# A change to a kernel

A Trainium2 kernel in raw Bass. Each change is traced through the code before it is run; then its result is given, and at the end why.

## The inputs

From the reference program:

~~~python
kernel_name = 'mk_conv_attn_hybrid_d2_conv_nchw384_r2_3d1904'
~~~

The reference program's inputs, by name, type and shape:

~~~text
x: float32 [16, 192, 32, 32]
L0_conv_ln_g: float32 [192, 32, 32]
L0_conv_ln_b: float32 [192, 32, 32]
L0_conv_wq_p: float32 [8, 24, 24]
L0_conv_bq_p: float32 [8, 24]
L0_conv_wq_d: float32 [192, 1, 3, 3]
L0_conv_bq_d: float32 [192]
L0_conv_wk_p: float32 [8, 24, 24]
L0_conv_bk_p: float32 [8, 24]
L0_conv_wk_d: float32 [192, 1, 3, 3]
L0_conv_bk_d: float32 [192]
L0_conv_wv_p: float32 [8, 24, 24]
L0_conv_bv_p: float32 [8, 24]
L0_conv_wv_d: float32 [192, 1, 3, 3]
L0_conv_bv_d: float32 [192]
L0_conv_alpha: float32 [8]
L0_conv_w_f: float32 [192, 192]
L0_conv_b_f: float32 [192]
L1_attn_W_qkv: float32 [576, 192]
L1_attn_W_proj: float32 [192, 192]
L1_attn_b_proj: float32 [192]
L1_ffn_gate_w: float32 [192, 4]
L1_ffn_gate_b: float32 [4]
L1_ffn_w1: float32 [4, 192, 768]
L1_ffn_b1: float32 [4, 768]
L1_ffn_w2: float32 [4, 768, 192]
L1_ffn_b2: float32 [4, 192]
~~~

## The kernel

This version passes the check below. Parts that the changes do not touch are left out, as marked.

~~~python
from contextlib import ExitStack
import concourse.bass as bass
from concourse import mybir
F32 = mybir.dt.float32
F32R = mybir.dt.float32r
BF16 = mybir.dt.bfloat16
I32 = mybir.dt.int32
U32 = mybir.dt.uint32
ALU = mybir.AluOpType
ACT = mybir.ActivationFunctionType
AX = mybir.AxisListType.X
NEG = -3.0e38
P = 128
BANK = 512
def hybrid_block_kernel(nc, x, ln_g, ln_b, conv_w, conv_bias_row, conv_taps, conv_bias, alpha_rows, w_f_t, b_f,
                        w_qkv_a, w_qkv_b, w_proj, w_proj_t, b_proj, gate_w_a, gate_w_b, gate_b, w1_a, w1_b, b1_t,
                        w2, b2, out):
    B, C, SH, SW = x.shape
# ... lines 19 to 25 left out
    XP = 1160
    SL = SH * PW
    TAPS = [3 * dy + dx for dy in range(3) for dx in range(3)]
    SHIFT = [PW * dy + dx for dy in range(3) for dx in range(3)]
    STACKS = [TAPS[:5], TAPS[5:]]
    KROWS = [(HC + 1) * len(s) for s in STACKS]
    H, D = 6, C // 6
    PAIR_GROUPS = 3
    SCALE = float(D) ** -0.5
    E = gate_w_a.shape[1]
    HID = w1_a.shape[1] // E
    J = HID // P
    CB = C - P
    CE = C + E
    QC = N // BANK
    TPC = BANK // P
    PAIRS = NH // 2
    W = 32
    ROUNDS = [(kind, n) for f in range(2) for kind, n in (("pair", 2 * f), ("pair", 2 * f + 1), ("values", f))]
    NR = len(ROUNDS)
    assert (N, C, CB, QC, HC * NH) == (1024, 192, 64, 2, C) and KROWS[0] <= P
# ... lines 47 to 52 stand in the diff
    EARLY = 5
    FRONT = EARLY + E
    FRONT_COL = NBLK + 1
    TABLE = FRONT_COL + 2 * FRONT
    scratch = nc.dram_tensor("padded_scratch", [C, XP], F32, kind="Internal").ap()
    inside_taps = nc.dram_tensor("inside_taps", [len(TAPS), SL], F32, kind="Internal").ap()
    routed = nc.dram_tensor("routed_rows", [NBLK * BANK, C], F32, kind="Internal").ap()
    answers = nc.dram_tensor("expert_rows", [NBLK * BANK, C], F32, kind="Internal").ap()
    zero_rows = nc.dram_tensor("zero_rows", [BANK, C], F32, kind="Internal").ap()
    tokens = nc.dram_tensor("token_rows", [B, P, NC, C], F32, kind="Internal").ap()
    with ExitStack() as ctx:
        base = (nc.sbuf_base + 31) // 32 * 32
        place = [0]
        def at(name, shape, dt, offset):
            return nc.alloc_sbuf_tensor_at(name, shape, dt, offset=base + offset)
        def size(shape, dt):
            n = 1
            for s in shape[1:]:
                n *= s
            return (n * (2 if dt == BF16 else 4) + 31) // 32 * 32
        def sb(name, shape, dt=F32):
            t = at(name, shape, dt, place[0])
            place[0] += size(shape, dt)
            return t
        def sb_split(name, shape):
            hi = sb(name + "_hi", shape, F32R)
            src = at(name + "_src", shape, F32, place[0])
# ... lines 80 to 88 left out
        assert 2 * PAIRS * RING + 2 * 4 * 2 * N <= place[0]
# ... lines 90 to 92 left out
        U = place[0]
# ... lines 94 to 97 left out
        assert TAB + size([1, TABLE], I32) <= place[0]
# ... lines 99 to 116 left out
        earlier = sb("earlier", [P, P])
        ones128 = sb("ones128", [P, P])
        before = sb("before", [P, E, E])
# ... lines 120 to 142 left out
        xn = at("xn", [HALF, 2, N], F32, place[0])
        v_sb = at("v_sb", [P, NC, C], F32, place[0])
        norm_sb = at("norm_sb", [P, 2 * P], F32, place[0] + 4 * NC * C)
        aT = at("aT", [P, 2 * P], F32, place[0] + 4 * NC * C + 4 * 2 * P)
        place[0] += 4 * 2 * N
        book_at = place[0]
        xpad = sb("xpad", [HALF, 2, XP])
        TP = slice(HALF, HALF + 1)
# ... lines 151 to 162 left out
        assert booked[0] <= place[0]
        R_T = place[0]
# ... lines 165 to 169 left out
        R = place[0]
        K = 1024
        QS = at("QS", [P, 2, H, BANK], F32R, R)
        qkt = at("qkt", [P, NC, PAIRS, P], F32, R)
        xhat = [at(f"xhat{j}", [P, TPC, 2 * P], F32, R + (68, 12)[j] * K) for j in range(2)]
        xhat2_at = [at("xhat2_0", [P, NC, C], F32, R + 16 * K)]
        routed_at = [R + 48 * K]
# ... lines 177 to 186 left out
        assert routed_at[0] <= R + 52 * K
        attn_t = at("attn_t", [2 * W, 2, P], F32, R + 22 * K)
        KS = at("KS", [P, H, N], F32R, R + 24 * K)
        qk_pair = [at(f"qk_pair{s}", [P, N], F32, R_T + 4 * K * s) for s in range(2)]
        QKh = at("QKh", [P, 3, N], F32R, R + 48 * K)
        QKl = at("QKl", [P, 3, N], F32R, R + 60 * K)
        vp = at("vp", [P, 2, N], F32, R + 54 * K)
        PT = [at(f"PT{h}", [P, NC, P], F32, R + (48 + 4 * h) * K) for h in range(H)]
        A_END = R + 72 * K
        assert base + A_END <= nc.sbuf_usable_end, (base + A_END, nc.sbuf_usable_end)
        wp_src = [at(f"wp_src{i}", [P, C], F32, R + 65 * K + 768 * i) for i in range(4)]
        bp_src = at("bp_src", [P, 2], F32, R + 69 * K)
        bp_row = at("bp_row", [P, 2, P], F32, R + 70 * K)
        bpb = at("bpb", [P, C], F32, R + 71 * K)
        wtap = [at(f"wtap{s}", [P, NH, CM], F32, R + 54 * K + 3 * K * s) for s in range(2)]
        mask_wide = at("mask_wide", [P, P], F32, R + 68 * K)
        inside = at("inside", [1, XP], F32, R + 60 * K)
        gw_bc = at("gate_w_bc", [P, C, E], F32, R + 51 * K)
        gtmp = at("gate_products", [P, E, C], F32, R_T + 8 * K)
        zeros = at("zeros", [P, TPC * C], F32, R + 48 * K)
        place[0] = TAB + size([1, TABLE], I32)
        bcur = [sb(f"bcur{n}", [P, BL]) for n in range(2)]
        cur = [sb(f"cur{n}", [P, 4 * W1L], F32R) for n in range(2)]
        assert place[0] <= book_end
        place[0] = book_end
        xgt = [sb(f"xgt{n}", [P, TPC, 2 * P]) for n in range(3)]
        X0 = [sb(f"X0_hi{n}", [P, BANK], F32R) for n in range(2)]
        X1 = [sb(f"X1_{n}", [P, BANK], F32R) for n in range(2)]
# ... lines 215 to 232 stand in the diff
            return ps[:, b * BANK:(b + n) * BANK]
        def sem(name):
            return ctx.enter_context(nc.semaphore(name))
        def sems(text):
            return map(sem, text.split())
        conv_ps, qkT_ps, logit_ps, attnT_ps, mix_ps, y_ps = sems("conv_ps qkT_ps logit_ps attnT_ps mix_ps y_ps")
        lnT_ps, qk_ps, v_ps, s_ps, pT_ps, pv_ps, norm_ps, o_ps, stat_ps, count_ps = sems(
            "lnT_ps qk_ps v_ps s_ps pT_ps pv_ps norm_ps o_ps stat_ps count_ps")
        conv_sb, e_sb, mix_sb, T_hi, qk_hi, v_done, exp_sb, PT_act, norm_cp, gexp_sb = sems(
            "conv_sb e_sb mix_sb T_hi qk_hi v_done exp_sb PT_act norm_cp gexp_sb")
        chain, qkT_sb, qkT_sb2, lm_sb, attn_sb, attnT_sb, y_sb, veps, xhat_sb, T_lo, qk_lo, mx_sb, PT_dve, linv_sb, at_sb, o_sb = sems(
            "chain qkT_sb qkT_sb2 lm_sb attn_sb attnT_sb y_sb veps xhat_sb T_lo qk_lo mx_sb PT_dve linv_sb at_sb o_sb")
        xtwice_sb = sem("xtwice_sb")
        veps2, xhat2_sb, gsub, rowsum_sb, count_sb, slot_sb, table_sb = sems(
            "veps2 xhat2_sb gsub rowsum_sb count_sb slot_sb table_sb")
        xstat, img_veps, xg_sb, xn_sb, xn_flat, wide_sb, rstd_sb, rstd2_sb, tb_sb, img_rstd = sems(
            "xstat img_veps xg_sb xn_sb xn_flat wide_sb rstd_sb rstd2_sb tb_sb img_rstd")
        ring_ld = [sem(f"ring_ld{p}") for p in range(PAIRS)]
        WAVES = [(0, 2 * P), (2 * P, BANK), (BANK, N)]
        key_ld = [[sem(f"key_ld{w}_{j}") for j in range(2)] for w in range(3)]
# ... lines 253 to 255 left out
        w_ld = {k: sem("w_ld_" + k) for k in "conv small proj qkv ln mask gate zero w1a w1b w2 bias".split()}
# ... lines 257 to 261 left out
        bcur_sb, xT_ps, xT_hi, xT_lo, up_ps, gelu_sb, lo_sb, down_ps, acc_ps, y_acc, yrow_sb = sems(
            "bcur_sb xT_ps xT_hi xT_lo up_ps gelu_sb lo_sb down_ps acc_ps y_acc yrow_sb")
# ... lines 264 to 291 left out
        def load_pairs(sp, i, h):
            sp.wait_ge(scr_w[h], 16 * (i + 1))
            for p in (2 * h, 2 * h + 1):
                for s, taps in enumerate(STACKS):
                    for j, tap in enumerate(taps):
# ... lines 297 to 302 left out
        def load_keys(queue, w, j, r, part):
            cols = slice(*WAVES[w])
            queue.dma_start(KS[D * r:D * (r + 1), j:H:2, cols].bitcast(F32),
                            part[64 + D * j:64 + D * (j + 1), :, cols].bitcast(F32)).then_inc(key_ld[w][j], 16)
        def load_queries(queue, w, j, r, part):
            cols, half = slice(*WAVES[w]), WAVES[w][0] // BANK
            inside_half = slice(WAVES[w][0] - BANK * half, WAVES[w][1] - BANK * half)
            queue.dma_start(QS[D * r:D * (r + 1), half, j:H:2, inside_half].bitcast(F32),
                            part[D * j:D * (j + 1), :, cols].bitcast(F32)).then_inc(query_ld[w][j], 16)
# ... lines 312 to 348 left out
        class Passage:
            def __init__(self, with_image):
                self.pieces, self.of, self.stat = [], [[] for _ in SOFT], {}
                taken = {"act": 0, "dve": 0}
                for n, (qc, h) in enumerate(SOFT):
# ... lines 354 to 386 left out
        UNITS = [(i, c) for i in range(B) for c in range(QC)]
# ... lines 388 to 392 left out
        def weights_of(r):
            return cur_early if r % 2 and r < EARLY else cur[r % 2]
        UNIT_OF = {finish_block(u): u for u in range(len(UNITS))}
        def acc_bank(r, tt):
            return 2 + (TPC * r + tt) % 5
        def wait_down(eng, n):
            if n % J == J - 1:
                eng.wait_ge(acc_ps, 2 * (n // J + 1))
            else:
                eng.wait_ge(down_ps, (J - 1) * (n // J) + n % J + 1)
        LATE = 7
        LATE_USES = []
        for r in range(-1, NBLK):
# ... lines 406 to 409 left out
            if r in UNIT_OF:
                LATE_USES += [("out", UNIT_OF[r], 0), ("out", UNIT_OF[r], 1)]
        LATE_USES += [("out", u, part) for u in range(len(UNITS)) if finish_block(u) >= NBLK for part in range(2)]
        @block.sync
        def _(sp):
# ... lines 415 to 422 left out
            for p in range(PAIRS):
                for s, taps in enumerate(STACKS):
# ... lines 425 to 432 left out
            sp.dma_start(gw_bc[:, P:C, :], gate_w_b[0:CB, :].partition_broadcast(P)).then_inc(w_ld["gate"], 16)
# ... lines 434 to 437 left out
            sp.dma_start(ident_g[P - HALF:HALF, HALF:HALF + E], gate_w_b[0:CB, :]).then_inc(w_ld["gate"], 16)
# ... lines 439 to 445 left out
            for i in range(B):
# ... lines 447 to 458 left out
                for j in range(2):
                    for r, part in enumerate((QKh, QKh, QKl)):
                        load_keys(sp, 1, j, r, part)
                for j in range(2):
                    for r, part in enumerate((QKh, QKl, QKh)):
                        load_queries(sp, 1, j, r, part)
                sp.wait_ge(qk_lo, NQ * (i + 1))
                for j in range(2):
                    for r, part in enumerate((QKh, QKh, QKl)):
                        load_keys(sp, 2, j, r, part)
# ... lines 469 to 471 left out
                for j in range(2):
                    for r, part in enumerate((QKh, QKl, QKh)):
                        load_queries(sp, 2, j, r, part)
# ... lines 475 to 480 left out
                else:
                    for n, part in enumerate((w1_a, w1_b)):
                        sp.dma_start(w_raw[:, :, (2 * n + 1) * W1L:(2 * n + 2) * W1L],
                                     part.rearrange("p (e f) -> p e f", e=E)).then_inc(w_ld["w1" + "ab"[n]], 16)
                    for e in range(E):
                        sp.dma_start(w_raw[:, e, 4 * W1L:WL].rearrange("p (j r c) -> p j r c", r=2, c=C)[:, :, 1, :],
                                     w2[:, J * e:J * (e + 1), :]).then_inc(w_ld["w2"], 16)
                    sp.dma_start(wb_all[:, :, 0:J], b1_t.rearrange("p (e j) -> p e j", e=E)).then_inc(w_ld["bias"], 16)
                    sp.dma_start(wb_all[:, :, J:BL], b2.partition_broadcast(P)).then_inc(w_ld["bias"], 16)
# ... lines 490 to 495 left out
            def load_weights(r):
                expert = sp.value_load(tab[0:1, expert_col(r):expert_col(r) + 1], min_val=0, max_val=E - 1)
                if r >= 2:
                    sp.wait_ge(up_ps, J * (r - 1))
                sp.dma_start(weights_of(r)[:, :].bitcast(F32), w_all[:, bass.ds(expert, 1), 0:4 * W1L].rearrange("p e f -> p (e f)").bitcast(F32)
                             ).then_inc(cur_ld[r % 2], 16)
            def load_block(r):
                if r >= 3:
                    sp.wait_ge(xT_ps, 2 * (r - 2))
                rows = block_rows_of(routed, r).rearrange("(p k) c -> p k c", k=TPC)
                sp.dma_start(xgt[r % 3][:, :, 0:C], rows).then_inc(xgt_ld[r % 3], 16)
                sp.dma_start(xgt[r % 3][:, :, C:2 * P], rows[:, :, P:C]).then_inc(xgt_ld[r % 3], 16)
# ... lines 508 to 537 left out
            for r in range(NBLK):
# ... lines 539 to 543 left out
                if r + 1 in UNIT_OF:
                    load_tokens(UNIT_OF[r + 1])
                if r:
                    store_block(r - 1)
                if r - 1 in UNIT_OF:
                    store_output(UNIT_OF[r - 1])
# ... lines 550 to 565 left out
        def _(pool):
# ... lines 567 to 624 left out
            def token_rstd(i, j):
                pool.wait_ge(veps, 2 * i + j + 1)
                ch = slice(TPC * j, TPC * (j + 1))
                g.tensor_tensor(rstd[:, 1, ch], rstd[:, 0, ch], minus_half[:, 0:TPC], ALU.pow).then_inc(rstd_sb, 1)
            def token_rstd2(i, j):
                pool.wait_ge(veps2, 2 * i + j + 1)
                ch = slice(TPC * j, TPC * (j + 1))
# ... lines 632 to 647 left out
            def split_first(e, n):
                split_weights(w_all[:, e, 2 * n * W1L:(2 * n + 1) * W1L],
                              w_all[:, e, (2 * n + 1) * W1L:(2 * n + 2) * W1L],
                              w_raw[:, e, (2 * n + 1) * W1L:(2 * n + 2) * W1L])
            def split_second(e):
                both, raw = (w[:, e, 4 * W1L:WL].rearrange("p (j r c) -> p j r c", r=2, c=C) for w in (w_all, w_raw))
# ... lines 654 to 681 left out
            def output_bias(i, j):
                ch = slice(TPC * j, TPC * (j + 1))
# ... lines 684 to 718 left out
            def copy_biases(r):
                expert = pool.value_load(tab[0:1, expert_col(r):expert_col(r) + 1], min_val=0, max_val=E - 1)
                if r >= 2:
                    pool.wait_ge(yrow_sb, 2 * (r - 1))
                g.tensor_copy(bcur[r % 2][:, :], wb_all[:, bass.ds(expert, 1), :].rearrange("p e f -> p (e f)")
# ... lines 724 to 738 left out
            pool.wait_ge(w_ld["bias"], 32)
# ... lines 740 to 751 left out
            for r in range(EARLY - 1, NBLK):
                if r + 1 < NBLK:
                    copy_biases(r + 1)
                if r + 2 in UNIT_OF:
                    fetch(UNIT_OF[r + 2])
# ... lines 757 to 760 left out
        def _(dve):
# ... lines 762 to 790 left out
            def shift(i, h):
# ... lines 792 to 798 left out
                rows = lambda a: a.rearrange("p (a b) -> p a b", b=SW)
                v.scalar_tensor_tensor(out=interior(h), in0=rows(x_sb[:, h, :]), scalar=img[:, 5:6],
                                       in1=rows(lnb[:, h, :]), op0=ALU.mult, op1=ALU.add).then_inc(xn_sb, 1)
# ... lines 802 to 820 left out
            for k, rows in enumerate((P, CB)):
                v.tensor_copy(bp_row[0:rows, k, :], bp_src[0:rows, k:k + 1].to_broadcast([rows, P])
# ... lines 823 to 834 left out
            def gate_columns(of, rows):
                link(v.tensor_tensor(gtmp[0:rows, :, :], of[:, 0:C].unsqueeze(1).to_broadcast([rows, E, C]),
                                     gw_bc[0:rows, :, :].rearrange("p c e -> p e c"), ALU.mult))
                link(v.tensor_reduce(of[:, C:CE], gtmp[0:rows, :, :], AX, ALU.add))
# ... lines 839 to 876 left out
            def token_stats(i, k, done, count, mv, veps_of, signal):
# ... lines 878 to 882 left out
                if k % TPC == TPC - 1:
                    link(v.bn_aggr(mv[:, k, :], tstat[:, k, :]))
                    ch = slice(k - TPC + 1, k + 1)
# ... lines 886 to 895 left out
            def low_channels(i, j):
                cols = slice(BANK * j, BANK * (j + 1))
# ... lines 898 to 1033 left out
            def slots(i):
                cols = slice(NC * i, NC * (i + 1))
# ... lines 1036 to 1042 left out
            def shares(i):
                cols = slice(NC * i, NC * (i + 1))
# ... lines 1045 to 1063 left out
            def front_table():
                places = order_r[TP, 0:FRONT]
                across = lambda a: a.unsqueeze(1).to_broadcast([1, FRONT, FRONT])
                down = lambda a: a.unsqueeze(2).to_broadcast([1, FRONT, FRONT])
# ... lines 1068 to 1072 left out
                link(v.tensor_tensor(at_place[TP, :, :], across(front_key[TP, :]), down(front_key[TP, :]), ALU.is_lt))
                link(v.tensor_reduce(front_rank[TP, :], at_place[TP, :, :], AX, ALU.add))
                for n, of in enumerate((tab_f[TP, 0:FRONT], places)):
                    link(v.tensor_tensor(at_place[TP, :, :], across(front_rank[TP, :]), down(places), ALU.is_equal))
# ... lines 1077 to 1103 left out
            for i in range(B):
# ... lines 1105 to 1178 left out
                for n, (qc, h) in enumerate(SOFT):
# ... lines 1180 to 1187 left out
                        second_normed(i, 0)
                for stage in range(H):
                    query_chunk(NC - 1, stage)
            def late_route(n):
                if n == 0:
                    second_normed(B - 1, 1)
                if n == 1:
                    routing(B - 1)
                if n == 3:
                    row_ranks(B - 1)
                if n == 5:
                    open_blocks(B - 1)
                if n == 7:
                    block_rows(B - 1)
                    slots(B - 1)
                if n == 9:
                    gate_weights(B - 1)
                if n == 11:
                    block_table(B - 1)
                    finish_table()
                if n == 13:
# ... lines 1209 to 1218 stand in the diff
                else:
                    v.tensor_tensor(X1[r % 2][64:P, :], bank(LATE)[64:P, :], X1[r % 2][64:P, :].bitcast(F32),
                                    ALU.subtract).then_inc(xT_lo, 1)
            def answer(r, pair):
                dve.wait_ge(acc_ps, 2 * r + pair + 1)
                if pair == 0:
                    dve.wait_ge(bcur_sb, r + 1)
                    if r >= 2:
                        dve.wait_ge(yrow_st[r % 2], 16 * (r // 2))
                for tt in (2 * pair, 2 * pair + 1):
                    v.tensor_tensor(y_sb2[r % 2][:, tt, :], bank(acc_bank(r, tt))[:, 0:C], bcur[r % 2][:, J:BL],
                                    ALU.add).then_inc(y_acc, 1)
                for tt in (2 * pair, 2 * pair + 1):
                    dve.wait_ge(y_acc, TPC * r + tt + 1)
                    ins = v.tensor_tensor(y_sb2[r % 2][:, tt, :], bank(acc_bank(r, tt))[:, C:2 * C],
                                          y_sb2[r % 2][:, tt, :], ALU.add)
                ins.then_inc(yrow_sb, 1)
            def combine(u, kk, a):
                i, c = UNITS[u]
                col = NC * i + TPC * c + kk
                if (kk, a) == (0, 0):
                    dve.wait_ge(tt_ld[u % 2], 16 * (u // 2 + 1))
                    dve.wait_ge(got_ld[u % 2], 16 * 2 * TPC * (u // 2 + 1))
                if a:
                    dve.wait_ge(comb, 2 * TPC * u + kk + 1)
                v.scalar_tensor_tensor(out=tt_sb[u % 2][:, kk, :], in0=got[u % 2][:, kk, a, :],
                                       scalar=share[:, a, col:col + 1], in1=tt_sb[u % 2][:, kk, :],
                                       op0=ALU.mult, op1=ALU.add).then_inc(comb, 1)
            TERMS = [(kk, a) for a in range(2) for kk in range(TPC)]
            low_x(0, 0)
            gating(B - 1)
# ... lines 1250 to 1263 stand in the diff
                if j in (1, 2, 3) and r in UNIT_OF:
                    for kk, a in TERMS[2 * j:2 * j + 2]:
                        combine(UNIT_OF[r], kk, a)
            for pair in range(2):
                answer(NBLK - 1, pair)
            for u in range(len(UNITS)):
                if finish_block(u) >= NBLK:
                    for kk, a in TERMS:
                        combine(u, kk, a)
        @block.scalar
        def _(act):
            a = nc.scalar
            def conv_out(i, r):
                kind, n = ROUNDS[r]
                act.wait_ge(conv_ps, NR * i + r + 1)
                if kind == "pair" and n >= 2:
                    act.wait_ge(qkT_ps, 2 * (PAIRS * i + n - 1))
                if i == 0 and r == 0:
                    act.wait_ge(w_ld["small"], 16 * 14)
                col = n if kind == "pair" else PAIRS + n
                dst = qk_pair[n % 2][:, :] if kind == "pair" else vp[:, n, :]
                a.activation(dst, bank(2 * (r % 2), 2), ACT.Identity, bias=convb[:, col:col + 1]).then_inc(conv_sb, 1)
            def conv_qk(i, p):
                act.wait_ge(qkT_ps, 2 * (PAIRS * i + p) + 2)
                a.activation(qkt[:, TPC:NC, p, :], bank(5).rearrange("p (k c) -> p k c", c=P), ACT.Copy
                             ).then_inc(qkT_sb2, 1)
            def channel_exp(i, f):
                act.wait_ge(lm_sb, 2 * i + f + 1)
                a.activation(lm[:, f, :], lm[:, f, :], ACT.Exp, bias=sm[:, f:f + 1],
                             accum_out=sm[:, 2 + f:3 + f]).then_inc(e_sb, 1)
            def mixing(i, f):
                act.wait_ge(mix_ps, 2 * i + f + 1)
                a.activation(mix[:, f, :], bank(6 + f)[:, 2 * P:2 * P + CE], ACT.Copy).then_inc(mix_sb, 1)
# ... lines 1297 to 1299 left out
            def high_channels(i, j):
                for n, dst in enumerate((T0, T1)):
                    act.wait_ge(lnT_ps, 4 * i + 2 * j + n + 1)
                    a.activation(dst[:, BANK * j:BANK * (j + 1)], bank(NORM_BANK[j] + n), ACT.Copy).then_inc(T_hi, 1)
            def values_out(i, k):
                act.wait_ge(v_ps, NC * i + k + 1)
                a.activation(v_sb[:, k, :], bank(value_bank(k))[:, 0:C], ACT.Copy).then_inc(v_done, 1)
            def exponentials(i, n):
# ... lines 1308 to 1311 left out
                a.activation(p_sb[n % NP][:, 0:P * (qc + 1)], score_place(n), ACT.Exp, bias=nmx[:, qc, h:h + 1],
                             accum_out=ls[:, qc, h:h + 1]).then_inc(exp_sb, 1)
            def blocks_out(i, n):
                qc, h = SOFT[n]
                for t in passage(i).of[n]:
                    eng, count, k0, nb = passage(i).pieces[t]
                    if eng == "act":
# ... lines 1319 to 1323 left out
                        a.activation(PT[h][:, k0:k0 + nb, :],
                                     bank(pass_bank(t))[:, 0:P * nb].rearrange("p (k q) -> p k q", q=P), ACT.Copy
                                     ).then_inc(PT_act, 1)
            def norms_out(i, qc):
# ... lines 1328 to 1330 left out
                a.activation(norm_sb[:, :], acc_of(qc)[:, 2 * P:4 * P], ACT.Copy).then_inc(norm_cp, 1)
            act.wait_ge(setup_pool, 1)
            for s, taps in enumerate(STACKS):
                nt = len(taps)
                for j, tap in enumerate(taps):
# ... lines 1336 to 1348 left out
            a.dma_start(wp_src[1][0:CB, :], w_proj[P:C, :]).then_inc(w_ld["proj"], 16)
            a.dma_start(wp_src[2][0:P, :], w_proj_t[0:P, :]).then_inc(w_ld["proj"], 16)
            a.dma_start(wp_src[3][0:CB, :], w_proj_t[P:C, :]).then_inc(w_ld["proj"], 16)
            a.dma_start(bp_src[:, 0:1], b_proj[0:P].rearrange("(p a) -> p a", a=1)).then_inc(w_ld["proj"], 16)
            a.dma_start(bp_src[0:CB, 1:2], b_proj[P:C].rearrange("(p a) -> p a", a=1)).then_inc(w_ld["proj"], 16)
# ... lines 1354 to 1364 left out
            for i in range(B):
# ... lines 1366 to 1380 left out
                for n in range(NQ):
# ... lines 1382 to 1387 left out
                        act.wait_ge(w_ld["zero"], 16)
                    act.wait_ge(qk_ps, NQ * i + n + 1)
                    a.activation(QKh[:, f, BANK * nh:BANK * (nh + 1)], bank(n % 4), ACT.Copy).then_inc(qk_hi, 1)
                    if n == QK_FIRST:
                        for k in range(2, 4):
                            values_out(i, k)
                for k in range(4, NC):
                    values_out(i, k)
                for n, (qc, h) in enumerate(SOFT):
                    exponentials(i, n)
                    if n:
                        blocks_out(i, n - 1)
                    if qc and h == 2:
                        norms_out(i, qc - 1)
                blocks_out(i, NU - 1)
                if i + 1 < B:
                    for r in range(2):
                        conv_out(i + 1, r)
                norms_out(i, NC - 1)
            def high_x(r, half):
                act.wait_ge(xT_ps, 2 * r + half + 1)
# ... lines 1409 to 1414 stand in the diff
                    act.wait_ge(out_st[u % 2], 32 * (u // 2))
                dst, rows = ((outs_a, P), (outs_b, CB))[part]
                a.activation(dst[u % 2][:, :], bank(LATE)[0:rows, :], ACT.Copy).then_inc(outs_sb, 1)
            for half in range(2):
                high_x(0, half)
            gate_exp(B - 1)
            for n in range(NT):
                r, j = n // J, n % J
# ... lines 1423 to 1439 stand in the diff
            for u in range(len(UNITS)):
                if finish_block(u) >= NBLK:
                    for part in range(2):
                        outputs(u, part)
        @block.tensor
        def _(pe):
            t = nc.tensor
            pe.wait_ge(setup_pool, 2)
            average_mean(pe, 0, 4)
            average_var(pe, 0, 4)
            pe.wait_ge(w_ld["proj"], 16 * 7)
            pe.wait_ge(setup_dve, 4)
            wa, wb, wta, wtb = wp_src[0], wp_src[1][0:CB, :], wp_src[2], wp_src[3][0:CB, :]
            for b, rows, la, lb in ((5, P, wa[:, 0:P], wb[:, 0:P]), (6, CB, wa[:, P:C], wb[:, P:C]),
                                    (7, P, bp_row[:, 0, :], bp_row[0:CB, 1, :])):
                t.matmul(bank(b)[0:rows, 0:C], la, wta[:, :], start=True, stop=False, skip_group_check=True)
                last = t.matmul(bank(b)[0:rows, 0:C], lb, wtb, start=False, stop=True, skip_group_check=True)
                if rows == CB:
                    t.matmul(bank(b)[CB:P, 0:C], la, wta[:, :], start=True, stop=False, skip_group_check=True)
                    last = t.matmul(bank(b)[CB:P, 0:C], lb, wtb, start=False, stop=True, skip_group_check=True)
# ... lines 1460 to 1463 left out
            def conv(i, r):
# ... lines 1465 to 1474 left out
                for nh in range(QC):
                    for s in range(2):
                        for j, (h, c0) in enumerate(tiles):
                            rhs = ring[h // 2][s][0:KROWS[s], h % 2, :].rearrange(
                                "p (a b) -> p a b", b=PW)[:, SH // QC * nh:SH // QC * (nh + 1), 0:SW]
                            last = t.matmul(bank(2 * (r % 2) + nh)[W * j:W * (j + 1), :],
                                            wconv[s][0:KROWS[s], h, c0:c0 + W], rhs,
                                            start=s == 0, stop=s == 1, skip_group_check=True)
                last.then_inc(conv_ps, 1)
            def conv_transposes(i, p):
# ... lines 1485 to 1487 left out
                for half, read in enumerate((qkT_sb, qkT_sb2)):
                    if p:
                        pe.wait_ge(read, PAIRS * i + p)
                    for kk in range(TPC):
                        k = TPC * half + kk
                        last = t.transpose(bank(4 + half)[:, P * kk:P * (kk + 1)],
                                           qk_pair[p % 2][:, P * k:P * (k + 1)], ident[:, :])
                    last.then_inc(qkT_ps, 1)
            def channel_products(i, f):
# ... lines 1497 to 1502 left out
                for k in range(NC):
                    for j in range(2):
                        last = t.matmul(bank(6 + f)[2 * W * j:2 * W * (j + 1), 0:2 * W], qkt[:, k, 2 * f + j, 2 * W:P],
                                        qkt[:, k, 2 * f + j, 0:2 * W], start=k == 0, stop=k == NC - 1,
                                        skip_group_check=True)
# ... lines 1508 to 1511 left out
            def mixing(i, f):
                pe.wait_ge(attnT_sb, 2 * i + f + 1)
                for j in range(2):
                    last = t.matmul(bank(6 + f)[2 * W * j:2 * W * (j + 1), 2 * P:2 * P + CE],
                                    attn_t[:, f, 2 * W * j:2 * W * (j + 1)], wf_t[:, 2 * f + j, :],
                                    start=True, stop=True, skip_group_check=True)
                last.then_inc(mix_ps, 1)
            def input_and_first_heads(i, k):
                o = bank(token_bank(k))
                t.matmul(o[:, 0:HALF], xn[:, 0, P * k:P * (k + 1)], ident[0:HALF, 0:HALF],
                         start=True, stop=False, skip_group_check=True)
                t.matmul(o[:, C:CE], xn[:, 0, P * k:P * (k + 1)], gcol[:, :], start=False, stop=False,
                         skip_group_check=True)
                t.matmul(o[:, HALF:CE], xn[:, 1, P * k:P * (k + 1)], ident_g[:, :], start=False, stop=False,
                         skip_group_check=True)
                t.matmul(o[:, 0:CE], vp[:, 0, P * k:P * (k + 1)], mix[:, 0, :], start=False, stop=False,
                         skip_group_check=True)
            def last_heads(i, k):
                t.matmul(bank(token_bank(k))[:, 0:CE], vp[:, 1, P * k:P * (k + 1)], mix[:, 1, :], start=False, stop=True,
                         skip_group_check=True).then_inc(y_ps, 1)
# ... lines 1532 to 1541 left out
            def queries_keys(i, n):
# ... lines 1543 to 1547 left out
                for m, (act_part, w_part) in enumerate(qkv):
# ... lines 1549 to 1552 left out
                    last = t.matmul(bank(n % 4), w_part[:, P * f:P * (f + 1)],
                                    act_part[:, BANK * nh:BANK * (nh + 1)], start=m == 0, stop=m == 4)
                last.then_inc(qk_ps, 1)
            def values_of_tokens(i, k):
                if value_bank(k) in [value_bank(m) for m in range(k)]:
                    pe.wait_ge(v_done, NC * i + max(m for m in range(k) if value_bank(m) == value_bank(k)) + 1)
                for m, (act_part, w_part) in enumerate(qkv):
                    last = t.matmul(bank(value_bank(k))[:, 0:C], act_part[:, P * k:P * (k + 1)],
# ... lines 1561 to 1575 left out
            def query_scores(i, n):
# ... lines 1577 to 1585 left out
                for k0 in range(0, P * (qc + 1), BANK):
                    keys = min(BANK, P * (qc + 1) - k0)
                    t.matmul(o[:, k0:k0 + keys], QS[0:96, qc // TPC, h, P * (qc % TPC):P * (qc % TPC + 1)], KS[0:96, h, k0:k0 + keys],
                             start=True, stop=k0 + keys < P * (qc + 1), skip_group_check=True)
                t.matmul(o[:, P * qc:P * (qc + 1)], ident_bf[:, :], keep_q[:, :], start=False, stop=True,
                         skip_group_check=True).then_inc(s_ps, 1)
# ... lines 1592 to 1607 left out
            def four_heads(i, qc):
# ... lines 1609 to 1613 left out
                for kb in range(qc + 1):
                    for h in range(4):
                        last = t.matmul(acc_of(qc)[D * h:D * (h + 1), 0:P], v_sb[:, kb, D * h:D * (h + 1)],
                                        PT[h][:, kb, :], start=kb == 0, stop=kb == qc, skip_group_check=True)
                last.then_inc(pv_ps, 1)
            def two_heads(i, qc):
                blocks_taken(i, H * qc + 5)
                for kb in range(qc + 1):
                    for j in range(2):
                        row, h = 2 * D * (kb % 2) + D * j, 4 + j
                        last = t.matmul(acc_of(qc)[row:row + D, P:2 * P], v_sb[:, kb, D * h:D * (h + 1)],
                                        PT[h][:, kb, :], start=kb < 2, stop=kb + 2 > qc, skip_group_check=True)
                last.then_inc(pv_ps, 1)
            def norms(i, qc):
                pe.wait_ge(wide_sb, NC * i + qc + 1)
                for half in range(2):
                    last = t.transpose(acc_of(qc)[:, P * (2 + half):P * (3 + half)],
                                       linv_wide[:, 4 * half:4 * (half + 1), :].rearrange("p h d -> p (h d)"),
                                       ident[:, :])
                last.then_inc(norm_ps, 1)
            def output_projection(i, qc):
                pe.wait_ge(at_sb, NC * i + qc + 1)
                rows = P if qc else 2 * D
                o = acc_of(qc)[:, 0:CE]
                t.matmul(o, aT[:, 0:P], w2pa[:, :], start=True, stop=False, skip_group_check=True)
                t.matmul(o, aT[0:rows, P:2 * P], w2pb[0:rows, :], start=False, stop=True, skip_group_check=True
                         ).then_inc(o_ps, 1)
            def counts(i):
# ... lines 1642 to 1647 left out
                t.matmul(o[:, 0:E], earlier[:, :], rowsum[:, :], start=True, stop=True, skip_group_check=True)
                t.matmul(o[:, E:2 * E], ones128[:, :], rowsum[:, :], start=True, stop=True, skip_group_check=True
# ... lines 1650 to 1653 left out
            for i in range(B):
# ... lines 1655 to 1704 left out
                for n, (qc, h) in enumerate(SOFT):
# ... lines 1706 to 1712 left out
                    if h == 5:
                        four_heads(i, qc)
                    if qc and h == 1:
                        two_heads(i, qc - 1)
                        norms(i, qc - 1)
                    if qc and h == 3:
                        output_projection(i, qc - 1)
                if i + 1 < B:
                    conv(i + 1, 1)
                two_heads(i, NC - 1)
                norms(i, NC - 1)
                if i + 1 < B:
                    conv_transposes(i + 1, 0)
                output_projection(i, NC - 1)
            pe.wait_ge(o_sb, NC * B)
            pe.wait_ge(w_split, 1)
            pe.wait_ge(front_sb, 1)
            def late_free(use):
                n = LATE_USES.index(use)
                if not n:
                    return
# ... lines 1734 to 1740 stand in the diff
                    pe.wait_ge(outs_sb, 2 * idx + part + 1)
            def x_transposes(r, half):
                late_free(("x", r, half))
                if half == 0:
                    pe.wait_ge(xgt_ld[r % 3], 32 * (r // 3 + 1))
                for tt in range(TPC):
                    last = t.transpose(bank(LATE)[:, P * tt:P * (tt + 1)], xgt[r % 3][:, tt, P * half:P * (half + 1)],
                                       ident[:, :])
                last.then_inc(xT_ps, 1)
            def out_transposes(u, part):
                late_free(("out", u, part))
                pe.wait_ge(comb, 2 * TPC * (u + 1))
                c0, rows = ((0, P), (P, CB))[part]
                for kk in range(TPC):
# ... lines 1755 to 1774 stand in the diff
                    "p e f -> p (e f)")
                pe.wait_ge(gelu_sb, n + 1)
                for pair in pairs:
                    for tt in (2 * pair, 2 * pair + 1):
                        if j == 0:
# ... lines 1780 to 1791 stand in the diff
                    elif pair == 1:
# ... lines 1793 to 1820 stand in the diff
                        out_transposes(u, part)
def kernel(**inputs):
    import numpy as np
    import concourse.bacc as bacc
    from concourse.bass_utils import run_bass_kernel_spmd
    a = {k: np.asarray(v) for k, v in inputs.items()}
    f = np.float32
    nh, hc = a["L0_conv_bq_p"].shape
    kinds = "qkv"
    def per_kind(parts):
        pad = np.zeros(parts[0].shape[:-1] + (32 - hc,), f)
        return np.ascontiguousarray(np.concatenate([parts[0], pad, parts[1], pad, parts[2]], axis=-1))
    conv_w = per_kind([a[f"L0_conv_w{k}_p"].transpose(2, 0, 1) for k in kinds])
    conv_bias_row = per_kind([a[f"L0_conv_b{k}_p"] for k in kinds])
    conv_taps = per_kind([a[f"L0_conv_w{k}_d"].reshape(nh, hc, 9).transpose(2, 0, 1) for k in kinds])
    conv_bias = np.ascontiguousarray(per_kind([a[f"L0_conv_b{k}_d"].reshape(nh, hc) for k in kinds]).T)
    alpha_rows = np.ascontiguousarray(np.repeat(a["L0_conv_alpha"], hc).reshape(2, -1).T)
    w = a["L1_attn_W_qkv"].reshape(6, 3, -1, a["L1_attn_W_qkv"].shape[1])
    c = w.shape[-1]
    k_, q_, v_ = (w[:, n].reshape(-1, c) for n in range(3))
    w_qkv = np.concatenate([part[64 * g:64 * (g + 1)] for g in range(3) for part in (q_, k_)] + [v_]).T
# ... lines 1842 to 1864 left out
~~~

## The check

Each version is built for the chip and then run in the instruction-level simulator with its race detector on. The run must end, and the outputs must be finite and agree with the reference within bounds. A version can fail by a data race, a semaphore race, a deadlock, NaN or inf, wrong values, a read of memory that it has not written, or a refusal by the build. The simulator fills memory that was never written with NaN and refuses most reads of bytes that still belong to an earlier tile.

## Change 1, to the kernel above

~~~diff
--- before.py
+++ after.py
@@ -47,6 +47,7 @@
     NBLK = 2 * B * N // BANK + E - 1
     OPENED = 2 * N // BANK
     NT = NBLK * J
+    GS = 3
     W1L = HID
     WL = 4 * W1L + J * 2 * C
     BL = J + C
@@ -215,18 +216,20 @@
         X2 = [sb(f"X2_lo{n}", [P, BANK], F32R) for n in range(2)]
         xhat2_at.append(at("xhat2_1", [P, NC, C], F32, place[0]))
         assert place[0] + 4 * NC * C <= R + 12 * K
+        X3 = [at(f"X3_hi{n}", [P, BANK], F32R, R + 12 * K + 2 * K * n) for n in range(2)]
         place[0] = max(place[0], R + 22 * K)
         g32 = sb("g32", [P, 2, BANK])
-        g_hi = sb("g_hi", [P, 2, BANK], F32R)
-        g_lo = sb("g_lo", [P, 2, BANK], F32R)
+        g_hi = sb("g_hi", [P, GS, BANK], F32R)
+        g_lo = sb("g_lo", [P, GS, BANK], F32R)
         y_sb2 = [sb(f"y_rows{n}", [P, TPC, C]) for n in range(2)]
+        got_at = place[0]
         got = [sb(f"got{n}", [P, TPC, 2, C]) for n in range(2)]
         tt_sb = [sb(f"tokens{n}", [P, TPC, C]) for n in range(2)]
         outs_a = [sb(f"outs_a{n}", [P, BANK]) for n in range(2)]
         outs_b = [sb(f"outs_b{n}", [CB, BANK]) for n in range(2)]
         assert base + place[0] <= nc.sbuf_usable_end, (base + place[0], nc.sbuf_usable_end)
-        cur_early = at("cur_early", [P, 4 * W1L], F32R, place[0] - 2 * 4 * (BANK + BANK))
-        assert place[0] - 2 * 4 * (BANK + BANK) + 4 * 4 * W1L <= A_END
+        cur_early = at("cur_early", [P, 4 * W1L], F32R, R + 52 * K)
+        assert got_at <= R + 52 * K and R + 52 * K + 4 * 4 * W1L <= place[0]
         ctx.enter_context(nc.sbuf_tensor("whole_map", [P, max(A_END, place[0]) // 4], F32))
         ps = ctx.enter_context(nc.psum_tensor("ps", [P, 8 * BANK], F32))
         def bank(b, n=1):
@@ -1209,10 +1212,10 @@
                     shares(B - 1)
             def low_part(n):
                 dve.wait_ge(gelu_sb, n + 1)
-                v.tensor_tensor(g_lo[:, n % 2, :], g32[:, n % 2, :], g_hi[:, n % 2, :].bitcast(F32),
+                v.tensor_tensor(g_lo[:, n % GS, :], g32[:, n % 2, :], g_hi[:, n % GS, :].bitcast(F32),
                                 ALU.subtract).then_inc(lo_sb, 1)
             def low_x(r, half):
-                dve.wait_ge(xT_hi, 2 * r + half + 1)
+                dve.wait_ge(xT_hi, 3 * r + half + 1)
                 if half == 0:
                     v.tensor_tensor(X2[r % 2][:, :], bank(LATE), X0[r % 2][:, :].bitcast(F32), ALU.subtract
                                     ).then_inc(xT_lo, 1)
@@ -1250,14 +1253,12 @@
             low_x(0, 1)
             for n in range(NT):
                 r, j = n // J, n % J
-                if j == 0 and r:
-                    answer(r - 1, 0)
                 low_part(n)
-                if j == 0 and r:
-                    answer(r - 1, 1)
+                if j in (0, 1) and r:
+                    answer(r - 1, j)
                 late_route(n)
-                if j in (2, 4) and r + 1 < NBLK:
-                    low_x(r + 1, j // 4)
+                if j in (2, 3) and r + 1 < NBLK:
+                    low_x(r + 1, j - 2)
                 if j == J - 1 and r + 1 in UNIT_OF:
                     for kk, a in TERMS[0:2]:
                         combine(UNIT_OF[r + 1], kk, a)
@@ -1409,6 +1410,8 @@
                 if r >= 2:
                     act.wait_ge(up_ps, J * (r - 1))
                 a.activation((X0, X1)[half][r % 2][:, :], bank(LATE), ACT.Copy).then_inc(xT_hi, 1)
+                if half:
+                    a.activation(X3[r % 2][CB:P, :], bank(LATE)[CB:P, :], ACT.Copy).then_inc(xT_hi, 1)
             def outputs(u, part):
                 act.wait_ge(outT_ps, 2 * u + part + 1)
                 if u >= 2 and part == 0:
@@ -1423,17 +1426,18 @@
                 act.wait_ge(up_ps, n + 1)
                 if j == 0:
                     act.wait_ge(bcur_sb, r + 1)
+                if n >= GS:
+                    wait_down(act, n - GS)
                 if n >= 2:
-                    wait_down(act, n - 2)
                     act.wait_ge(lo_sb, n - 1)
                 b1 = bcur[r % 2][:, j:j + 1]
                 a.activation(g32[:, n % 2, :], bank(n % 2), ACT.Gelu, bias=b1)
-                a.activation(g_hi[:, n % 2, :], bank(n % 2), ACT.Gelu, bias=b1).then_inc(gelu_sb, 1)
-                if j in (2, 4) and r + 1 < NBLK:
-                    high_x(r + 1, j // 4)
+                a.activation(g_hi[:, n % GS, :], bank(n % 2), ACT.Gelu, bias=b1).then_inc(gelu_sb, 1)
+                if j in (2, 3) and r + 1 < NBLK:
+                    high_x(r + 1, j - 2)
                 if j == 5 and r in UNIT_OF:
                     outputs(UNIT_OF[r], 0)
-                if j == 0 and r - 1 in UNIT_OF:
+                if j == 1 and r - 1 in UNIT_OF:
                     outputs(UNIT_OF[r - 1], 1)
             if NBLK - 1 in UNIT_OF:
                 outputs(UNIT_OF[NBLK - 1], 1)
@@ -1734,7 +1738,7 @@
                 kind, idx, part = LATE_USES[n - 1]
                 if kind == "x":
                     pe.wait_ge(xT_lo, 2 * idx + part + 1)
-                    pe.wait_ge(xT_hi, 2 * idx + part + 1)
+                    pe.wait_ge(xT_hi, 3 * idx + 2 * part + 1)
                 elif kind == "count":
                     pe.wait_ge(count_sb, B)
                 else:
@@ -1755,20 +1759,26 @@
                     last = t.transpose(bank(LATE)[0:rows, P * kk:P * (kk + 1)], tt_sb[u % 2][:, kk, c0:c0 + rows],
                                        ident[:, :])
                 last.then_inc(outT_ps, 1)
-            def up(n):
-                r, j = n // J, n % J
-                if n >= 2:
-                    pe.wait_ge(gelu_sb, n - 1)
+            def up_pair(p):
+                r, j = 2 * p // J, 2 * p % J
+                w = weights_of(r)
+                x0, x1, x2, x3 = X0[r % 2], X1[r % 2], X2[r % 2], X3[r % 2]
                 if j == 0:
                     pe.wait_ge(cur_ld[r % 2], 16 * (r // 2 + 1))
-                    pe.wait_ge(xT_hi, 2 * (r + 1))
-                    pe.wait_ge(xT_lo, 2 * (r + 1))
-                w = weights_of(r)
-                x0, x1, x2 = X0[r % 2], X1[r % 2], X2[r % 2]
-                for m, (act_part, part) in enumerate(((x0, 0), (x0, 1), (x2, 0), (x1, 2), (x1, 3))):
-                    last = t.matmul(bank(n % 2), w[:, W1L * part + P * j:W1L * part + P * (j + 1)], act_part[:, :],
-                                    start=m == 0, stop=m == 4)
-                last.then_inc(up_ps, 1)
+                    pe.wait_ge(xT_hi, 3 * r + 1)
+                    pe.wait_ge(xT_lo, 2 * r + 1)
+                for q in range(2):
+                    if p:
+                        pe.wait_ge(gelu_sb, 2 * p + q - 1)
+                    for m, (act_part, part) in enumerate(((x0, 0), (x0, 1), (x2, 0), (x1, 2))):
+                        if (j, q, m) == (0, 0, 3):
+                            pe.wait_ge(xT_hi, 3 * (r + 1))
+                            pe.wait_ge(xT_lo, 2 * (r + 1))
+                        t.matmul(bank(q), w[:, W1L * part + P * (j + q):W1L * part + P * (j + q + 1)], act_part[:, :],
+                                 start=m == 0, stop=False, skip_group_check=True)
+                for q, (rows, x1_hi) in enumerate(((slice(0, CB), x1), (slice(CB, P), x3))):
+                    t.matmul(bank(q), w[rows, W1L * 3 + P * (j + q):W1L * 3 + P * (j + q + 1)], x1_hi[rows, :],
+                             start=False, stop=True, skip_group_check=True).then_inc(up_ps, 1)
             def down(n, pairs, expert):
                 r, j = n // J, n % J
                 w2j = w_all[:, bass.ds(expert, 1), 4 * W1L + 2 * C * j:4 * W1L + 2 * C * (j + 1)].rearrange(
@@ -1780,12 +1790,12 @@
                             pos = TPC * r + tt - 5
                             if pos >= 0:
                                 pe.wait_ge(yrow_sb, 2 * (pos // TPC) + pos % TPC // 2 + 1)
-                        t.matmul(bank(acc_bank(r, tt))[:, 0:2 * C], g_hi[:, n % 2, P * tt:P * (tt + 1)], w2j,
+                        t.matmul(bank(acc_bank(r, tt))[:, 0:2 * C], g_hi[:, n % GS, P * tt:P * (tt + 1)], w2j,
                                  start=j == 0, stop=False, skip_group_check=True)
                     if pair == 0:
                         pe.wait_ge(lo_sb, n + 1)
                     for tt in (2 * pair, 2 * pair + 1):
-                        last = t.matmul(bank(acc_bank(r, tt))[:, 0:C], g_lo[:, n % 2, P * tt:P * (tt + 1)],
+                        last = t.matmul(bank(acc_bank(r, tt))[:, 0:C], g_lo[:, n % GS, P * tt:P * (tt + 1)],
                                         w2j[:, 0:C], start=False, stop=j == J - 1, skip_group_check=True)
                     if j == J - 1:
                         last.then_inc(acc_ps, 1)
@@ -1793,28 +1803,22 @@
                         last.then_inc(down_ps, 1)
             for half in range(2):
                 x_transposes(0, half)
-            up(0)
+            up_pair(0)
             for n in range(NT):
                 r, j = n // J, n % J
-                begins = r > 0 and j == 0
+                if j % 2 == 0 and n + 2 < NT:
+                    up_pair(n // 2 + 1)
                 if r == FRONT and j == 0:
                     pe.wait_ge(table_sb, 1)
                 if j == 0:
                     expert = pe.value_load(tab[0:1, expert_col(r):expert_col(r) + 1], min_val=0, max_val=E - 1)
-                if n + 1 < NT and not (r > 0 and j == 1):
-                    up(n + 1)
-                if j in (1, 3) and r + 1 < NBLK:
-                    x_transposes(r + 1, j // 3)
-                if j in (4, 5) and r in UNIT_OF:
-                    out_transposes(UNIT_OF[r], j - 4)
-                if begins:
-                    down(n, [0], expert)
-                    up(n + 2)
-                    down(n, [1], expert)
-                else:
-                    down(n, [0, 1], expert)
+                down(n, [0, 1], expert)
+                if j in (0, 1) and r + 1 < NBLK:
+                    x_transposes(r + 1, j)
                 if n == 4:
                     counts(B - 1)
+                if j in (3, 5) and r in UNIT_OF:
+                    out_transposes(UNIT_OF[r], (j - 3) // 2)
             for u in range(len(UNITS)):
                 if finish_block(u) >= NBLK:
                     for part in range(2):
~~~

### Trace

1. Hunks in order.
 - `GS = 3` added.
 - `X3` (two F32R tiles) at R+12K. `g_hi` and `g_lo` go from 2 to 3 slots, `got_at` is recorded, and `cur_early` moves to R+52K.
 - `low_part`: slots modulo GS. `low_x`: wait becomes `3 * r + half + 1`.
 - DVE loop: `answer(r-1, j)` after `low_part` at j = 0, 1; `low_x` at j = 2, 3.
 - `high_x`: second copy out of bank LATE into X3 rows 64:128, with a third `xT_hi` increment.
 - ACT loop: `wait_down(n - GS)`, `high_x` at j = 2, 3, `outputs(…, 1)` at j = 1.
 - `late_free`: `3 * idx + 2 * part + 1`.
 - PE: `up_pair` replaces `up`; the last product is split into 64-row halves. `down` uses the GS slots. The PE loop is reordered.

2. Space. From R+22K: g32 4K (26K), g_hi 6K (32K), g_lo 6K (38K), y_sb2 6K (44K = `got_at`), got 12K (56K), tt_sb 6K (62K), outs_a 4K (66K), outs_b 4K (70K). W1L is HID; with j reaching 5, J is 6 and HID 768, so `cur_early` takes 12K, R+52K to R+64K. Both parts of its assert hold (44 ≤ 52, 64 ≤ 70). The end at R+70K is below A_END at R+72K, which the passing version already asserts fits.

3. Does X3 overwrite live data? R+12K to R+16K lies after xhat2_1 (asserted to end by R+12K) and before xhat2_0 at R+16K. Older tenants include xhat[1] and QS. The first X3 write waits on `xT_ps`, raised by PE after all score matmuls in its program, so it cannot reach live QS.

4. `cur_early` now covers got[1], tt_sb and outs_a[0]. It serves r = 1 and 3 only. Unit traffic follows the finishing blocks, and the pool loop that prints `fetch(UNIT_OF[r + 2])` starts at r = 4. `load_weights(r)` for later r waits `up_ps` J(r-1), past those reads. `finish_block` and the first load's waits are left out, so this is not fully closed by print.

5. Slot turnover. Gelu n = 3 writes g_hi[0] after `wait_down(act, 0)`. Its `lo_sb >= 2` frees g32[1], used by n = 1. n = 2 takes unused slot 2. `low_part(3)` waits for gelu 3, hence for down 0. At n = 8, wait_down(5) has 5 % 6 = 5 and becomes `acc_ps >= 2`, all of block 0. These close.

6. Up banks. p = 1, q = 0 waits `gelu_sb >= 1` and q = 1 waits `>= 2`, freeing banks 0 and 1. Each half-row matmul increments `up_ps`, two per pair, so J per block stays true. The halves use row tiles 0 and 64 but write different banks, so the row-tile rule about one bank is met. Operands start at the same partitions: w[64:128] with X3[64:128].

7. Is q = 1 given the right weights? It needs low weights in rows 64:128 of part 3. The old code already used part 2 on all of X1, whose lower half is the low residue of the same channels (xgt columns C:2P repeat P:C). That needs w1_b repeated in both halves, and `split_first` splits all rows. The host lines making w1_b are left out, but the old product implies the repetition. Only the low-by-low term is dropped.

8. Deadlock, block r to r+1. PE issues up_pair for n+2, n+3 at even j before down(n). At j = 0, x(r+1,0) follows down. x(r+1,1) after j = 1 waits `xT_hi` and `xT_lo` from ACT and DVE at j = 2; their gelu needs up 6r+2, issued at j = 0. Good. up_pair of block r+1 at j = 4 needs `low_x(r+1,1)` at j = 3, whose gelu needs the up issued at j = 0.
 down at j = 0 with tt = 3 waits `answer(r-1,1)`, now after low_part(6r+1). That gelu's up was issued at 6r-2 and its wait_down(6r-2) is met. The out transposes at j = 3 need combines at j = 3; `outputs(…,1)` at j = 1 follows a gelu whose up is already issued. counts at n = 4 waits for the n = 3 work, and x(2,0) then waits for `count_sb`. No cycle appears.

9. xT_hi values for r = 0: X0 makes 1, X1 makes 2, X3 makes 3. `late_free` for part 1 waits 3, so the next transposes come after the X3 copy. up_pair waits 1 for x0, then 3 before m = 3. For r = 1: 4, 5, 6; high_x(2) waits `up_ps >= 6`, covering block 0's X3 reads. All PE orders hold.

10. What orders the two readers of bank LATE at half = 1? ACT does X1 from `bank(LATE)` (increment to 3r+2), then X3 from `bank(LATE)[CB:P, :]` (to 3r+3). DVE's `low_x(r, 1)` waits `3 * r + half + 1`, that is 3r+2, then reads `bank(LATE)[64:P, :]`. So the value releasing DVE is the one preceding ACT's X3 read. For r = 0: DVE is released at 2 while ACT starts the copy that yields 3. Same bank 7, same partitions 64 to 127, two engines.

11. Is some other wait between them? `low_x(0, 1)` follows `gating(B - 1)` and low_x(0,0), none depending visibly on the third increment. In the loop, DVE at j = 3 passes `low_part` (gelu j = 3, which ACT finishes before high_x) and comes to `xT_hi`. ACT has no wait on `xT_lo` before X3. The pair is unordered for every r, with close overlap likely.

12. Is that pair a fault, both being reads? The Trainium skill's PSUM page says two engines on one bank and quadrant at once raise a collision, ScalarE read with VectorE read included, and colliding reads return wrong data. Before the change DVE waited for ACT's only copy, so the bank had one reader at a time. The X1 values themselves are ordered: DVE reads X1 after its write, and X3 is separate memory.

13. Weighing: counts, slots, space and the wait graph close as far as printed. The unordered ACT and DVE access to bank 7, quadrants 2 and 3, remains in every block. The forecast is a PSUM bank conflict reported as a race; the doubt is whether the check counts two reads.

Verdict before the run: it fails with a data race (chance of passing: 42 in 100).

### Result

The version failed with a data race.

~~~text
PsumBankConflict: PSUM bank conflict (core 0): DVE READ(ps) and the earlier Activation READ(ps) both use PSUM bank 7, partitions 64-95, and nothing orders them: the earlier instruction is Activation instruction #2237 and engine DVE is only synchronized with Activation instructions through #2236.
Prior Instruction I-25271 : ACT Activation out=[dt.float32r@X3_hi0_198_set+32768:[[512, 64], [1, 512]]] in=[dt.float32@ps_set+265728:[[4096, 64], [1, 512]], 0, 1, 0] func=ActivationFunctionType.Copy  update:S[xT_hi]++1
Current Instruction I-16411 : DVE TensorTensor wait:S[xT_hi]>=2 out=[dt.float32r@X1_0_193_set+32768:[[512, 64], [1, 512]]] in=[dt.float32@ps_set+265728:[[4096, 64], [1, 512]], dt.float32@X1_0_193_set+32768:[[512, 64], [1, 512]]] op=AluOpType.subtract  update:S[xT_lo]++1
~~~

## Trying a fix

Steps 10 to 12 found this fault. The message pairs the DVE subtract, released by `xT_hi` >= 2, with Activation instruction #2237, the copy into `X3_hi0` from bank 7; DVE is synchronized only through #2236. The repair is to make `low_x` half 1 wait for 3r + 3, keeping 3r + 1 for half 0.

~~~diff
--- before.py
+++ after.py
@@ -1216,5 +1216,5 @@
                                 ALU.subtract).then_inc(lo_sb, 1)
             def low_x(r, half):
-                dve.wait_ge(xT_hi, 3 * r + half + 1)
+                dve.wait_ge(xT_hi, 3 * r + 2 * half + 1)
                 if half == 0:
                     v.tensor_tensor(X2[r % 2][:, :], bank(LATE), X0[r % 2][:, :].bitcast(F32), ALU.subtract
~~~

`3 * r + 2 * half + 1` gives 1 and 3 for block 0, so DVE reads bank 7 only after both ACT copies of half 1. ACT waits for no DVE result between them, so no cycle is added. `late_free` and `up_pair` already count three increments per block. The remaining risk is a fault the early stop hid: the moved `cur_early` against earlier tenants or later fetches, or values from the split product. That risk looks modest. Chance of passing: 83 in 100.

The patched version passed the check.

The run confirms that waiting for both ACT copies closes the reported conflict, and the check found no later fault behind it, though the patched version was not run on a chip. The patch cures the fault. It gives up only the overlap of DVE's subtract with the X3 copy, which was the fault itself. Making ACT wait for `xT_lo` before the X3 copy could serve too; no run tested that.

## Why change 1 failed

The deciding rule stands in the message and in the Trainium skill's PSUM page: two engines on one bank and quadrant must be ordered, reads against reads included. Before the change ACT made a single copy for half 1, and DVE's wait covered it.

A chip would be harmed if the reads coincide: that page reports `PSUM_COLLISION` and wrong data for a ScalarE read against a VectorE read. Not run on a chip.

The trace in hindsight. The forecast was right. Step 10 decided it, and step 11 rightly found no other wait between the reads. Step 12 applied the read-against-read rule; the doubt in step 13 whether the check counts two reads is settled. The recounts agree: the space total of R+70K, the `xT_hi` values 1 to 6, `up_ps >= 6` and the `tt` = 3 wait. Steps 3, 4, 7 and 11 lean on left-out lines, as does step 8 for the order of the uses of bank `LATE` and for `counts`. The patched version changes one wait and keeps the slots and addresses, and its run in the simulator found no deadlock or overlap.

To carry over. When a change adds an access to a PSUM bank, a read included, after the increment that releases another engine's access to that bank, check that some wait, on either engine, orders the two, or that they use different 32-partition quadrants.
